# Masked multi-head attention followed by directional graph convolution with layer normalisation

A Trainium2 kernel in raw Bass, and a series of changes to it. Each change is traced through the code, then its result is given.

The first phase walks over the batches with one step per unit of head and row block, and software-pipelines the steps across the engines. TensorE computes scores, transposes and products into PSUM; VectorE adds `neg_adj` and takes row extrema, and ScalarE applies `Exp` in place in four rotating `probs` slots. The second phase runs graph convolution steps: TensorE forms feature similarities in the two `ps_u` banks, VectorE negates and scales them into `delta`, ScalarE exponentiates them, and further products mix the rows. Operands of the projections, the feature similarities and the products that mix the rows are split into a high and a low part, and three of their cross terms are summed. Order between engines, and between dependent instructions of one engine other than TensorE, comes from counting semaphores; most awaited values are computed from batch, step and row.

## The inputs

The reference program's inputs, by name, type and shape:

~~~text
x: float32 [16, 512, 384]
adj: float32 [16, 512, 512]
L0_gnn_Wq: float32 [384, 384]
L0_gnn_bq: float32 [384]
L0_gnn_Wk: float32 [384, 384]
L0_gnn_bk: float32 [384]
L0_gnn_Wv: float32 [384, 384]
L0_gnn_bv: float32 [384]
L0_gnn_beta: float32 []
L1_gnn_Wl: float32 [2, 384, 384]
L1_gnn_bl: float32 [2, 384]
L1_gnn_Ws: float32 [2, 384, 384]
L1_gnn_bs: float32 [2, 384]
L1_gnn_Wr: float32 [2, 384, 384]
L1_gnn_br: float32 [2, 384]
L1_gnn_ln_w: float32 [2, 384]
L1_gnn_ln_b: float32 [2, 384]
~~~

## The kernel

This version passes the check below. Parts that the changes do not touch are left out, as marked.

~~~python
import concourse.bass as bass
from concourse import mybir
from contextlib import ExitStack
F32 = mybir.dt.float32
F32R = mybir.dt.float32r
ALU = mybir.AluOpType
ACT = mybir.ActivationFunctionType
P = 128
MASKED = 9.0e15
LN_EPS = 1e-5
GCN_LN_EPS = 1e-12
GCN_SUM_EPS = 1e-10
def cols(t, size=P):
    return slice(t * size, (t + 1) * size)
TERMS = [(1, 0), (0, 1), (0, 0)]
def attention_phase(nc, x, adj, wq, bq, wk, bk, wv, bv, beta, x1_out):
    NB, N, D = x.shape
    H, HD = 12, 32
    R, C = N // P, D // P
    HG = P // HD
    G = H // HG
    UN = G * R * HG
    QSCALE = -1.0 / float(HD) ** 0.5
# ... lines 24 to 26 left out
    with ExitStack() as ctx:
        def sb(name, shape, dt=F32):
            return ctx.enter_context(nc.sbuf_tensor(name, shape, dt))
        def pb(name, shape):
            return ctx.enter_context(nc.psum_tensor(name, shape, F32))
        def sem(name):
            return ctx.enter_context(nc.semaphore(name))
# ... lines 34 to 52 left out
        STACKED = [(0, 2), (0, 3), (1, 2), (1, 3)]
# ... lines 54 to 76 left out
        h_hi_ready, h_lo_ready = sem("a_h_hi_ready"), sem("a_h_lo_ready")
        qk_mm, qk_hi, qk_lo = sem("a_qk_mm"), sem("a_qk_hi"), sem("a_qk_lo")
        stack_in = [sem(f"a_stack_in{t}") for t in range(G)]
        v_mm, v_ready = sem("a_v_mm"), sem("a_v_ready")
        scores_mm, shifted, exp_done = sem("a_scores_mm"), sem("a_shifted"), sem("a_exp_done")
        pt_mm, pt_by_act, pt_by_dve = sem("a_pt_mm"), sem("a_pt_by_act"), sem("a_pt_by_dve")
        pv_mm, ctx_t_ready = sem("a_pv_mm"), sem("a_ctx_t_ready")
        inv_ready, out_mm, out_scaled = sem("a_inv_ready"), sem("a_out_mm"), sem("a_out_scaled")
        x1_added, x1_stored = sem("a_x1_added"), sem("a_x1_stored")
        def by_dve(u):
            return u % 3 == 2
        def act_moved(u):
            return 2 * (u // 3) + min(u % 3 + 1, 2)
        def dve_moved(u):
            return (u + 1) // 3
        ACT_MOVES, DVE_MOVES = act_moved(UN - 1), dve_moved(UN - 1)
        def unit(u):
            return u // (R * HG), u // HG % R, (u // (R * HG)) * HG + u % HG
        DMAS_PER_GROUP = HG * len(STACKED)
        QK_STEPS = {1: 0, 2: 10}
        OUT_STEP = 6
        STATS_STEP, Z_STEP, HT_STEP = 18, 22, 25
        QK0_STEP = 28
        V_STEP = 34
        T_LAG, PV_LAG = 2, 7
        V_BANK = OUT_BANK = [2, 0, 1, 2]
        def walk(eng, body):
            body(0, 0, False, True, True)
            with eng.Fori(0, (NB - 2) // 2) as i:
                body(i * 2 + 1, 1, True, True, True)
                body(i * 2 + 2, 0, True, True, True)
            body(NB - 1, 1, True, True, False)
            body(NB, 0, True, False, False)
        block = ctx.enter_context(nc.Block())
        @block.sync
        def _(sp):
# ... lines 113 to 123 left out
            def stack_group(b, par, t):
# ... lines 125 to 129 left out
                for j in range(HG):
                    for s, (q, k) in enumerate(STACKED):
# ... lines 132 to 134 left out
                        ).then_inc(stack_in[t], 16)
            def body(b, par, prev, cur, nxt):
                c = b + 1
                if cur:
                    if prev:
                        sp.wait_ge(scores_mm, b * UN - UN + 2 * R * HG)
                        sp.sem_inc(settled_sp, 1)
                    stack_group(b, par, 1)
                if prev:
                    for r in range(R):
                        sp.wait_ge(x1_added, b * R - R + r + 1)
                        sp.sem_inc(settled_sp, 1)
                        sp.dma_start(x1_v[b - 1][:, r], x1_sb[:, r]).then_inc(x1_stored, 16)
                if nxt:
                    sp.sem_inc(settled_sp, 1)
                    sp.dma_start(x_sb[:, 1 - par], x_v[c]).then_inc(x_in, 16)
                    if prev:
                        sp.wait_ge(x1_stored, b * R * 16)
                        sp.sem_inc(settled_sp, 1)
                    sp.wait_ge(neg_ready, b + 1)
                    sp.sem_inc(settled_sp, 1)
                    sp.dma_start(adj_raw[:, :, :], adj_v[c]).then_inc(adj_in, 16)
                if cur:
                    if prev:
                        sp.wait_ge(scores_mm, b * UN)
                        sp.sem_inc(settled_sp, 1)
                    stack_group(b, par, 2)
                if nxt:
                    sp.wait_ge(scores_mm, b * UN + R * HG)
                    sp.sem_inc(settled_sp, 1)
                    stack_group(c, 1 - par, 0)
# ... lines 166 to 200 left out
            def body(b, par, prev, cur, nxt):
                if prev:
                    for r in range(R):
                        pool.wait_ge(out_scaled, b * R - R + r + 1)
                        pool.tensor_tensor(x1_sb[:, r], x1_sb[:, r], x_sb[:, 1 - par, r], ALU.add
                                           ).then_inc(x1_added, 1)
                if nxt:
                    prepare(b + 1, 1 - par, False)
# ... lines 209 to 211 left out
        def _(pe):
            def transpose_h(c, ch):
                for r in range(R):
                    last = nc.tensor.transpose(ps_mm[ch][:, cols(r)], z[:, r, cols(ch)], ident[:, :])
                last.then_inc(ht_mm, 1)
            def project_qk(t, m, ch):
                for n, (a, h) in enumerate(TERMS):
                    last = nc.tensor.matmul(ps_mm[m][:, :], w_part[a][:, m, ch, cols(t)], h_part[h][:, ch, :],
                                            start=(ch == 0 and n == 0), stop=(ch == C - 1 and n == 2))
                if ch == C - 1:
                    last.then_inc(qk_mm, 1)
            def project_v(r, ch):
                for n, (h, a) in enumerate(TERMS):
                    last = nc.tensor.matmul(ps_mm[V_BANK[r]][:, 0:D], h_part[h][:, ch, cols(r)],
                                            w_part[a][:, 2, ch, :],
                                            start=(ch == 0 and n == 0), stop=(ch == C - 1 and n == 2))
                if ch == C - 1:
                    last.then_inc(v_mm, 1)
            def v_bank_free(c, r):
                if r == 0:
                    pe.wait_ge(h_lo_ready, c * C + C)
                elif r == 3:
                    pe.wait_ge(v_ready, c * R + 1)
                else:
                    pe.wait_ge(qk_lo, c * 2 * G + r)
            def body(b, par, prev, cur, nxt):
                c = b + 1
                for n in range(UN if cur else PV_LAG + HG):
# ... lines 240 to 289 left out
                    if prev and OUT_STEP <= n < OUT_STEP + R:
# ... lines 291 to 299 left out
                        for t in range(G):
                            last = nc.tensor.transpose(ps_mm[OUT_BANK[r]][:, cols(t)], ctx_t[:, t, cols(r)], ident[:, :])
                        last.then_inc(out_mm, 1)
                    if nxt:
                        if HT_STEP <= n < HT_STEP + C:
# ... lines 305 to 338 left out
        def _(act):
            def relu_h(c, ch):
                act.wait_ge(ht_mm, c * C + ch + 1)
                act.activation(h_hi[:, ch, :], ps_mm[ch][:, :], ACT.Relu).then_inc(h_hi_ready, 1)
            def move_qk(b, par, t, m, prev):
                act.wait_ge(qk_mm, b * 2 * G + 2 * t + m + 1)
                if m == 0:
                    if t == 2:
                        act.wait_ge(stack_in[0], b * 16 * DMAS_PER_GROUP + 16 * DMAS_PER_GROUP)
                    elif prev:
                        act.wait_ge(stack_in[t + 1], b * 16 * DMAS_PER_GROUP)
                act.activation(qk_src[:, (par + t) % 2, 2 * m, :], ps_mm[m][:, :], ACT.Identity,
                               bias=bias_qk[:, m, t:t + 1]).then_inc(qk_hi, 1)
            def body(b, par, prev, cur, nxt):
                for n in range(UN if cur else PV_LAG):
                    for t, at in QK_STEPS.items():
                        if cur and n in (at + 3, at + 6):
                            move_qk(b, par, t, (n - at) // 3 - 1, prev)
                    if nxt:
                        if HT_STEP < n <= HT_STEP + C:
                            relu_h(b + 1, n - HT_STEP - 1)
                        if n in (QK0_STEP + 3, QK0_STEP + 6):
                            move_qk(b + 1, 1 - par, 0, (n - QK0_STEP) // 3 - 1, True)
                    if cur:
                        t, r, h = unit(n)
                        act.wait_ge(shifted, b * UN + n + 1)
                        act.activation(probs[:, n % 4, :], probs[:, n % 4, :], ACT.Exp, scale=-1.0,
                                       bias=neg_max[:, n:n + 1], accum_out=row_sum[:, par, r, h:h + 1]
                                       ).then_inc(exp_done, 1)
                    u = n - T_LAG
                    if not by_dve(u) and ((u >= 0 and cur) or (u < 0 and prev)):
                        act.wait_ge(pt_mm, b * UN + u + 1)
                        if u // HG >= 2 or prev:
                            act.wait_ge(pv_mm, b * G * R + u // HG - 1)
                        act.activation(probs_t[:, u % 8, :, :], ps_probs_t[u % 2][:, :].rearrange(
                            "p (k q) -> p k q", k=R), ACT.Copy).then_inc(pt_by_act, 1)
                    g = (n - 1 - PV_LAG) // HG
                    if (n - 1 - PV_LAG) % HG == 0 and g % R == R - 1 and ((g >= 0 and cur) or (g == -1 and prev)):
                        t = g % (G * R) // R
                        act.wait_ge(pv_mm, b * G * R + g + 1)
                        if g >= 0:
                            act.wait_ge(out_mm, b * R)
                        act.activation(ctx_t[:, t, :], ps_ctx[:, :], ACT.Copy).then_inc(ctx_t_ready, 1)
            for ch in range(C):
                relu_h(0, ch)
            act.wait_ge(setup, 7)
# ... lines 385 to 388 left out
        def _(dve):
# ... lines 390 to 392 left out
            def stats(c, par, r):
                if r == 0:
                    dve.wait_ge(x_in, c * 16 + 16)
                    dve.wait_ge(aggr_done, c * R)
                nc.vector.bn_stats(bn[:, r, :], x_sb[:, par, r]).then_inc(stats_done, 1)
            def aggregate(c, r):
                dve.wait_ge(stats_done, c * R + r + 1)
                if r == 0:
                    dve.wait_ge(z_ready, c * R)
                dve.sem_inc(settled_dve, 1)
                nc.vector.bn_aggr(mean_var[:, r, :], bn[:, r, :]).then_inc(aggr_done, 1)
            def normalise(c, par, r):
                dve.wait_ge(rstd_ready, c + 1)
                dve.wait_ge(ht_mm, c * C)
                nc.vector.tensor_scalar(z[:, r], x_sb[:, par, r], mean_var[:, r, 0:1], rstd[:, r:r + 1],
                                        ALU.subtract, ALU.mult).then_inc(z_ready, 1)
            def split_h(c, ch):
                dve.wait_ge(h_hi_ready, c * C + ch + 1)
                nc.vector.scalar_tensor_tensor(out=h_lo[:, ch, :], in0=ps_mm[ch][:, :], scalar=0.0,
                                               in1=h_hi[:, ch, :].bitcast(F32), op0=ALU.max, op1=ALU.subtract
                                               ).then_inc(h_lo_ready, 1)
            def split_qk(b, par, t, m):
                dve.wait_ge(qk_hi, b * 2 * G + 2 * t + m + 1)
                ring = (par + t) % 2
                nc.vector.scalar_tensor_tensor(out=qk_src[:, ring, 2 * m + 1, :], in0=ps_mm[m][:, :],
                                               scalar=bias_qk[:, m, t:t + 1],
                                               in1=qk_src[:, ring, 2 * m, :].bitcast(F32),
                                               op0=ALU.add, op1=ALU.subtract).then_inc(qk_lo, 1)
            def move_v(c, par, r, prev):
                dve.wait_ge(v_mm, c * R + r + 1)
                if prev:
                    dve.wait_ge(pv_mm, c * G * R - G * R)
                nc.vector.tensor_tensor(v_sb[:, par, r], ps_mm[V_BANK[r]][:, 0:D], bias_v[:, :], ALU.add
                                        ).then_inc(v_ready, 1)
            def body(b, par, prev, cur, nxt):
                c = b + 1
                for n in range(UN if cur else OUT_STEP + R + 1):
                    for t, at in QK_STEPS.items():
                        if cur and n in (at + 4, at + 7):
                            split_qk(b, par, t, (n - at - 1) // 3 - 1)
                    if prev and n == OUT_STEP - 1:
                        dve.wait_ge(exp_done, b * UN)
                        nc.vector.reciprocal(inv_sum[:, :, :], row_sum[:, 1 - par]).then_inc(inv_ready, 1)
                    if prev and OUT_STEP < n <= OUT_STEP + R:
                        r = n - OUT_STEP - 1
                        dve.wait_ge(out_mm, b * R - R + r + 1)
                        if r == 0:
                            dve.wait_ge(inv_ready, b)
                            if not cur:
                                dve.wait_ge(x1_stored, b * R * 16 - R * 16)
                        nc.vector.tensor_tensor(
                            x1_sb[:, r].rearrange("p (h d) -> p h d", d=HD),
                            ps_mm[OUT_BANK[r]][:, 0:D].rearrange("p (h d) -> p h d", d=HD),
                            inv_sum[:, r, :].unsqueeze(2).to_broadcast([P, H, HD]), ALU.mult
                        ).then_inc(out_scaled, 1)
                    if nxt:
                        for r in range(R):
                            if n == STATS_STEP + r // 2:
                                stats(c, 1 - par, r)
                        for r in range(R):
                            if n == STATS_STEP + 1 + r // 2:
                                aggregate(c, r)
                            if n == Z_STEP + r // 2:
                                normalise(c, 1 - par, r)
                        if HT_STEP + 1 < n <= HT_STEP + 1 + C:
                            split_h(c, n - HT_STEP - 2)
                        if n in (QK0_STEP + 4, QK0_STEP + 7):
                            split_qk(c, 1 - par, 0, (n - QK0_STEP - 1) // 3 - 1)
                        if n >= V_STEP + 3 and (n - V_STEP) % 3 == 0 and n <= V_STEP + 3 * R:
                            move_v(c, 1 - par, (n - V_STEP) // 3 - 1, prev)
                    if cur:
                        t, r, h = unit(n)
                        if n == 0:
                            dve.wait_ge(neg_ready, b + 1)
                        dve.wait_ge(scores_mm, b * UN + n + 1)
                        if prev or n >= 4:
                            dve.wait_ge(pt_mm, b * UN + n - 3)
                        dve.sem_inc(settled_dve, 1)
                        nc.vector.tensor_tensor_reduce(
                            out=probs[:, n % 4, :], in0=ps_scores[n % 2][:, :], in1=neg_adj[:, par, r],
                            scale=1.0, scalar=3.0e38, op0=ALU.add, op1=ALU.min,
                            accum_out=neg_max[:, n:n + 1]).then_inc(shifted, 1)
                    u = n - T_LAG
                    if by_dve(u) and ((u >= 0 and cur) or (-2 <= u < 0 and prev)):
                        dve.wait_ge(pt_mm, b * UN + u + 1)
                        if u // HG >= 2 or prev:
                            dve.wait_ge(pv_mm, b * G * R + u // HG - 1)
                        nc.vector.tensor_copy(probs_t[:, u % 8, :, :], ps_probs_t[u % 2][:, :].rearrange(
                            "p (k q) -> p k q", k=R)).then_inc(pt_by_dve, 1)
            for r in range(R):
                stats(0, 0, r)
            for r in range(R):
                aggregate(0, r)
            dve.wait_ge(weights_in, 48)
            dve.wait_ge(consts_in, 64)
            nc.vector.tensor_scalar(w_raw[:, 0], w_raw[:, 0], QSCALE, None, ALU.mult).then_inc(setup, 1)
            nc.vector.tensor_scalar(bias_qk[:, 0, :], bias_qk[:, 0, :], QSCALE, None, ALU.mult).then_inc(setup, 1)
            nc.vector.tensor_scalar(neg_beta[:, :], neg_beta[:, :], -1.0, None, ALU.mult).then_inc(setup, 1)
            for r in range(R):
                normalise(0, 0, r)
# ... lines 493 to 502 left out
            for r in range(R):
                move_v(0, 0, r, False)
            walk(dve, body)
def convolution_phase(nc, x1_in, adj, wl, bl, ws, bs, wr, br, gain, shift, out):
    NB, N, D = x1_in.shape
    L = wl.shape[0]
    R, C = N // P, D // P
    STEPS = 2 * L
    U_SCALE = 1.0 / float(D) ** 0.5
    x1_v = x1_in.rearrange("b (r p) d -> b p r d", p=P)
    out_v = out.rearrange("b (r p) d -> b p r d", p=P)
    adj_v = adj.rearrange("b (r p) n -> b p r n", p=P)
    with ExitStack() as ctx:
        def sb(name, shape, dt=F32):
            return ctx.enter_context(nc.sbuf_tensor(name, shape, dt))
        def pb(name, shape):
            return ctx.enter_context(nc.psum_tensor(name, shape, F32))
        def sem(name):
            return ctx.enter_context(nc.semaphore(name))
        LEFT, RIGHT, SELF = 0, 1, 2
# ... lines 523 to 536 left out
        h_lo = sb("b_h_lo", [P, C, N], F32R)
        h_part = [h_hi, h_lo]
        h_full = sb("b_h_full", [P, 2, N])
        bn_x = sb("b_bn_x", [P, R, 6])
        mv_x = sb("b_mv_x", [P, R, 2])
        var_x = sb("b_var_x", [P, R])
        rstd_x = sb("b_rstd_x", [P, R])
        adj_sb = sb("b_adj", [P, 2, R, N])
        delta = sb("b_delta", [P, R, N])
        neg_max = sb("b_neg_max", [P, R])
        exp_sum = sb("b_exp_sum", [P, R])
        delta_sum = sb("b_delta_sum", [P, R])
        diag = sb("b_diag", [P, R])
        diag_out = sb("b_diag_out", [P, P])
        denom = sb("b_denom", [P, 3, R])
        full = sb("b_full", [P, 4, D])
        rows = sb("b_rows", [P, 2, 2, R, D], F32R)
        own = sb("b_own", [P, R, D])
        at = sb("b_at", [P, R, 2, R, P], F32R)
# ... lines 556 to 568 left out
        const_made = sem("b_const_made")
        wt_mm, wt_hi, wt_lo = sem("b_wt_mm"), sem("b_wt_hi"), sem("b_wt_lo")
        x1_loaded = [sem(f"b_x1_loaded{q}") for q in range(2)]
        adj_loaded = [sem(f"b_adj_loaded{q}") for q in range(2)]
        stats_x, aggr_x = sem("b_stats_x"), sem("b_aggr_x")
        eps_x, rstd_x_ready = sem("b_eps_x"), sem("b_rstd_x_ready")
        z_ready, ht_mm = sem("b_z_ready"), sem("b_ht_mm")
        h_hi_ready, h_full_ready, h_lo_ready = sem("b_h_hi_ready"), sem("b_h_full_ready"), sem("b_h_lo_ready")
        u_mm, u_neg, exp_done = sem("b_u_mm"), sem("b_u_neg"), sem("b_exp_done")
        delta_ready, diag_ready = sem("b_delta_ready"), sem("b_diag_ready")
        denom_steps, denom_ready = sem("b_denom_steps"), sem("b_denom_ready")
        rows_mm, full_ready = sem("b_rows_mm"), sem("b_full_ready")
        rows_hi, rows_lo = sem("b_rows_hi"), sem("b_rows_lo")
        at_mm, at_hi, at_lo, at_diag_ready = sem("b_at_mm"), sem("b_at_hi"), sem("b_at_lo"), sem("b_at_diag_ready")
        mixed_mm, mixed_ready = sem("b_mixed_mm"), sem("b_mixed_ready")
        stats_m, aggr_m = sem("b_stats_m"), sem("b_aggr_m")
        var_ready, rstd_ready = sem("b_var_ready"), sem("b_rstd_ready")
        y_ready, y_gained, y_shifted, y_done = sem("b_y_ready"), sem("b_y_gained"), sem("b_y_shifted"), sem("b_y_done")
        stored = sem("b_stored")
        PRODUCTS = [(r, m) for r in range(R) for m in (LEFT, RIGHT, SELF)]
        SPLIT = [(r, m) for r in range(R) for m in (LEFT, RIGHT)]
        AT_AFTER = {4: 0, 6: 1, 8: 2, 10: 3}
        FEATURES_AFTER = {0: (0, 1), 1: (2,)}
        def walk(eng, pair):
            pair(0, False, True)
            with eng.Fori(1, NB // 2 - 1) as i:
                pair(i, True, True)
            pair(NB // 2 - 1, True, False)
# ... lines 597 to 602 left out
        MATRICES = [(l, m) for l in range(L) for m in range(3)]
        block = ctx.enter_context(nc.Block())
        @block.sync
        def _(sp):
# ... lines 607 to 609 left out
            for l in range(L):
                for m, v in enumerate((bl, br, bs)):
                    sp.dma_start(bias[:, l, m, :], v[l].partition_broadcast(P)).then_inc(consts_in, 16)
            sp.dma_start(gain_row[:, :], gain[L - 1].partition_broadcast(P)).then_inc(consts_in, 16)
            sp.dma_start(shift_row[:, :], shift[L - 1].partition_broadcast(P)).then_inc(consts_in, 16)
# ... lines 615 to 617 left out
            def load_x1(b, q, r):
                sp.dma_start(x1[:, q, r], x1_v[b][:, r]).then_inc(x1_loaded[q], 16)
            def load_adj(b, q):
                sp.dma_start(adj_sb[:, q], adj_v[b]).then_inc(adj_loaded[q], 16)
            def pair(i, leading, following):
                for q in range(2):
# ... lines 624 to 627 left out
                    for r in range(R):
# ... lines 629 to 631 left out
                        if following:
                            load_x1(i * 2 + 2 + q, q, r)
            sp.wait_ge(wt_mm, len(MATRICES) * C)
            for q in range(2):
                for r in range(R):
# ... lines 637 to 641 left out
        def _(pool):
# ... lines 643 to 653 left out
            def rstd_of_x(k):
                pool.wait_ge(aggr_x, k * R + R)
                pool.sem_inc(settled_pool, 1)
                pool.tensor_scalar(var_x[:, :], mv_x[:, :, 1], LN_EPS, None, ALU.add).then_inc(eps_x, 1)
                pool.wait_ge(eps_x, k + 1)
                pool.tensor_tensor(rstd_x[:, :], var_x[:, :], minus_half[:, :], ALU.pow
                                   ).then_inc(rstd_x_ready, 1)
# ... lines 661 to 672 left out
            def mask_diagonal(e, r):
                pool.wait_ge(at_hi, e * R + r + 1)
                pool.wait_ge(at_lo, e * R + r + 1)
                for side in (LEFT, RIGHT):
                    last = pool.tensor_tensor(at_diag[:, r, side, :, :], at[:, r, :, r, :].bitcast(F32),
                                              masks[:, side, :].unsqueeze(1).to_broadcast([P, 2, P]), ALU.mult)
                last.then_inc(at_diag_ready, 1)
            def rstd_of_mixed(e, r):
                pool.wait_ge(var_ready, e * R + r + 1)
                pool.tensor_tensor(rstd_m[:, r:r + 1], var_m[:, r:r + 1], minus_half[:, 0:1], ALU.pow
                                   ).then_inc(rstd_ready, 1)
            def affine(i, q, r):
                n = i * 2 * R + q * R + r + 1
                pool.wait_ge(y_ready, n)
                pool.tensor_tensor(y[:, r], y[:, r], gain_row[:, :], ALU.mult).then_inc(y_gained, 1)
                pool.wait_ge(y_gained, n)
                pool.tensor_tensor(y[:, r], y[:, r], shift_row[:, :], ALU.add).then_inc(y_shifted, 1)
            def split_rows(e, k):
                r, m = SPLIT[k]
                pool.wait_ge(rows_hi, e * len(SPLIT) + k + 1)
                pool.tensor_tensor(rows[:, m, 1, r, :], full[:, k % 4, :],
                                   rows[:, m, 0, r, :].bitcast(F32), ALU.subtract).then_inc(rows_lo, 1)
# ... lines 695 to 722 left out
        def _(pe):
            pe.wait_ge(const_made, 6)
            pe.wait_ge(weights_in, 16 * len(MATRICES))
            for n, tile in enumerate(raw):
                for c in range(C):
                    if n * C + c >= 2:
                        pe.wait_ge(wt_lo, n * C + c - 1)
                    for o in range(C):
                        last = nc.tensor.transpose(ps_rows[(n * C + c) % 2][:, cols(o)], tile[:, o, cols(c)],
                                                   ident[:, :])
                    last.then_inc(wt_mm, 1)
            def features(e, c, first=False):
                if c == 0:
                    pe.wait_ge(z_ready, e * R + R)
                if c < 2 and not first:
                    pe.wait_ge(at_hi, e * R - 1 + c)
                    pe.wait_ge(at_lo, e * R - 1 + c)
                if c == 2:
                    pe.wait_ge(h_lo_ready, e * C + 1)
                for r in range(R):
                    last = nc.tensor.transpose(ps_t[c % 2][:, cols(r)], z[:, r, cols(c)], ident[:, :])
                last.then_inc(ht_mm, 1)
            def similarities(e):
                pe.wait_ge(h_hi_ready, e * C + C)
                pe.wait_ge(h_lo_ready, e * C + C)
                for r in range(R):
                    pe.wait_ge(u_neg, e * R + max(r - 1, 0))
                    for c in range(C):
                        for n, (a, b) in enumerate(TERMS):
                            last = nc.tensor.matmul(ps_u[r % 2][:, :], h_part[a][:, c, cols(r)], h_part[b][:, c, :],
                                                    start=(c == 0 and n == 0), stop=(c == C - 1 and n == 2))
                    last.then_inc(u_mm, 1)
            def projections(e, l):
                for k, (r, m) in enumerate(PRODUCTS):
                    pe.wait_ge(full_ready, e * len(PRODUCTS) + max(k - 1, 0))
                    for c in range(C):
                        for n, (a, b) in enumerate(TERMS):
                            last = nc.tensor.matmul(ps_rows[k % 2][:, 0:D], h_part[a][:, c, cols(r)],
                                                    w_part[b][:, l, m, c, :],
                                                    start=(c == 0 and n == 0), stop=(c == C - 1 and n == 2))
                    last.then_inc(rows_mm, 1)
                    if k in AT_AFTER:
                        transpose_delta(e, AT_AFTER[k])
            def transpose_delta(e, r):
                pe.wait_ge(delta_ready, e * R + r + 1)
                if r >= 2:
                    pe.wait_ge(at_hi, e * R + r - 1)
                    pe.wait_ge(at_lo, e * R + r - 1)
                else:
                    pe.wait_ge(h_lo_ready, e * C + C)
                for k in range(R):
                    last = nc.tensor.transpose(ps_t[r % 2][:, cols(k)], delta[:, r, cols(k)], ident[:, :])
                last.then_inc(at_mm, 1)
            def mix(e, r):
                if r == 0:
                    pe.wait_ge(rows_lo, e * len(SPLIT) + len(SPLIT) - 1)
                if r == R - 1:
                    pe.wait_ge(rows_lo, e * len(SPLIT) + len(SPLIT))
                pe.wait_ge(at_diag_ready, e * R + r + 1)
                pe.wait_ge(mixed_ready, e * R + max(r - 1, 0))
                blocks = [(LEFT if k > r else RIGHT, k, at[:, r, :, k, :]) for k in range(R) if k != r]
                blocks += [(side, r, at_diag[:, r, side, :, :]) for side in (LEFT, RIGHT)]
                for j, (side, k, weights) in enumerate(blocks):
                    for n, (a, b) in enumerate(TERMS):
                        last = nc.tensor.matmul(ps_mixed[r % 2][:, 0:D], weights[:, a, :], rows[:, side, b, k, :],
                                                start=(j == 0 and n == 0),
                                                stop=(j == len(blocks) - 1 and n == 2))
                last.then_inc(mixed_mm, 1)
            def pair(i, leading, following):
                for s in range(STEPS):
# ... lines 793 to 804 left out
        def _(act):
            for k in range(len(MATRICES) * C):
                (l, m), c = MATRICES[k // C], k % C
                act.wait_ge(wt_mm, k + 1)
                act.activation(w_hi[:, l, m, c, :], ps_rows[k % 2][:, 0:D], ACT.Copy).then_inc(wt_hi, 1)
            act.wait_ge(consts_in, 16 * (3 * L + 4))
            def features(e, i, s):
                for c in range(C):
                    act.wait_ge(ht_mm, e * C + c + 1)
                    if s < 2:
                        act.activation(h_hi[:, c, :], ps_t[c % 2][:, :], ACT.Relu).then_inc(h_hi_ready, 1)
                    else:
                        act.wait_ge(h_lo_ready, e * C + max(c - 1, 0))
                        act.activation(h_full[:, c % 2, :], ps_t[c % 2][:, :], ACT.Relu,
                                       bias=shift_col[:, c:c + 1], scale=gain_col[:, c:c + 1]
                                       ).then_inc(h_full_ready, 1)
                        act.activation(h_hi[:, c, :], ps_t[c % 2][:, :], ACT.Relu,
                                       bias=shift_col[:, c:c + 1], scale=gain_col[:, c:c + 1]
                                       ).then_inc(h_hi_ready, 1)
            def exponentials(e, r):
                act.wait_ge(u_neg, e * R + r + 1)
                if r == 0:
                    act.wait_ge(denom_steps, e * 3)
                act.activation(delta[:, r, :], delta[:, r, :], ACT.Exp, scale=-1.0,
                               bias=neg_max[:, r:r + 1], accum_out=exp_sum[:, r:r + 1]
                               ).then_inc(exp_done, 1)
            def split_rows(e, k):
                r, m = SPLIT[k]
                act.wait_ge(full_ready, e * len(PRODUCTS) + PRODUCTS.index((r, m)) + 1)
                if k == 0:
                    act.wait_ge(mixed_mm, e * R)
                act.activation(rows[:, m, 0, r, :], full[:, k % 4, :], ACT.Copy).then_inc(rows_hi, 1)
            def split_weights(e, r):
                act.wait_ge(at_mm, e * R + r + 1)
                if r == 0:
                    act.wait_ge(mixed_mm, e * R)
                act.activation(at[:, r, 0], ps_t[r % 2][:, :].rearrange("p (k q) -> p k q", k=R),
                               ACT.Copy).then_inc(at_hi, 1)
            def pair(i, leading, following):
                for s in range(STEPS):
                    e = i * STEPS + s
                    for r in range(R):
                        exponentials(e, r)
                    for k in range(4):
                        split_rows(e, k)
                    split_weights(e, 0)
                    split_rows(e, 4)
                    split_weights(e, 1)
                    split_rows(e, 5)
                    split_weights(e, 2)
                    split_rows(e, 6)
                    split_weights(e, 3)
# ... lines 857 to 862 left out
        def _(dve):
# ... lines 864 to 869 left out
            def stats_of_x(i, q, r):
                if r == 0:
                    dve.wait_ge(x1_loaded[q], (i * R + R) * 16)
                nc.vector.bn_stats(bn_x[:, r, :], x1[:, q, r]).then_inc(stats_x, 1)
            def moments_of_x(i, q):
                k, e = i * 2 + q, i * STEPS + q
                dve.wait_ge(z_ready, e * R)
                for r in range(R):
                    dve.wait_ge(stats_x, k * R + r + 1)
                    dve.sem_inc(settled_dve, 1)
                    nc.vector.bn_aggr(mv_x[:, r, :], bn_x[:, r, :]).then_inc(aggr_x, 1)
            def scale_x(i, q, r):
                k, e = i * 2 + q, i * STEPS + q
                if r == 0:
                    dve.wait_ge(rstd_x_ready, k + 1)
                    dve.wait_ge(ht_mm, e * C)
                nc.vector.tensor_scalar(z[:, r], x1[:, q, r], mv_x[:, r, 0:1], rstd_x[:, r:r + 1],
                                        ALU.subtract, ALU.mult).then_inc(z_ready, 1)
            def split_features(e, s, c):
                dve.wait_ge(h_hi_ready, e * C + c + 1)
                if s < 2:
                    nc.vector.scalar_tensor_tensor(
                        out=h_lo[:, c, :], in0=ps_t[c % 2][:, :], scalar=0.0,
                        in1=h_hi[:, c, :].bitcast(F32), op0=ALU.max, op1=ALU.subtract).then_inc(h_lo_ready, 1)
                else:
                    nc.vector.tensor_tensor(h_lo[:, c, :], h_full[:, c % 2, :], h_hi[:, c, :].bitcast(F32),
                                            ALU.subtract).then_inc(h_lo_ready, 1)
            def negate_u(e, r):
                dve.wait_ge(u_mm, e * R + r + 1)
                dve.wait_ge(at_mm, e * R)
                dve.wait_ge(diag_ready, e * R)
                nc.vector.tensor_scalar(delta[:, r, :], ps_u[r % 2][:, :], -U_SCALE, None, ALU.mult, ALU.min,
                                        accum_out=neg_max[:, r:r + 1]).then_inc(u_neg, 1)
            def weigh(i, e, q, r):
                dve.wait_ge(exp_done, e * R + r + 1)
                if r == 0:
                    dve.wait_ge(adj_loaded[q], i * 16 + 16)
                    dve.wait_ge(denom_ready, e)
                nc.vector.tensor_tensor_reduce(out=delta[:, r, :], in0=delta[:, r, :], in1=adj_sb[:, q, r],
                                               scale=1.0, scalar=0.0, op0=ALU.mult, op1=ALU.add,
                                               accum_out=delta_sum[:, r:r + 1]).then_inc(delta_ready, 1)
            def take_diagonal(e, r):
                dve.wait_ge(delta_ready, e * R + r + 1)
                dve.wait_ge(diag_ready, e * R + r)
                dve.wait_ge(mixed_ready, e * R)
                nc.vector.tensor_tensor_reduce(out=diag_out[:, :], in0=delta[:, r, cols(r)], in1=ident[:, :],
                                               scale=1.0, scalar=0.0, op0=ALU.mult, op1=ALU.add,
                                               accum_out=diag[:, r:r + 1]).then_inc(diag_ready, 1)
            def add_bias(e, l, k):
                r, m = PRODUCTS[k]
                dve.wait_ge(rows_mm, e * len(PRODUCTS) + k + 1)
                if m == SELF:
                    dve.wait_ge(mixed_ready, e * R)
                    to = own[:, r, :]
                else:
                    n = SPLIT.index((r, m))
                    dve.wait_ge(rows_lo, e * len(SPLIT) + max(n - 3, 0))
                    to = full[:, n % 4, :]
                nc.vector.tensor_tensor(to, ps_rows[k % 2][:, 0:D], bias[:, l, m, :], ALU.add
                                        ).then_inc(full_ready, 1)
            def split_weights(e, r):
                dve.wait_ge(at_hi, e * R + r + 1)
                nc.vector.tensor_tensor(at[:, r, 1], ps_t[r % 2][:, :].rearrange(
                    "p (k q) -> p k q", k=R), at[:, r, 0].bitcast(F32), ALU.subtract).then_inc(at_lo, 1)
            def finish_mix(i, e, s, r):
                dve.wait_ge(mixed_mm, e * R + r + 1)
                dve.wait_ge(diag_ready, e * R + R)
                dve.wait_ge(full_ready, e * len(PRODUCTS) + len(PRODUCTS))
                if r == 0:
                    if s in (1, 2):
                        dve.wait_ge(z_ready, e * R + 2 * R)
                    else:
                        dve.wait_ge(y_ready, i * 2 * R + (R if s == 3 else 0))
                nc.vector.scalar_tensor_tensor(out=mixed[:, r], in0=own[:, r, :], scalar=diag[:, r:r + 1],
                                               in1=ps_mixed[r % 2][:, 0:D], op0=ALU.mult, op1=ALU.add
                                               ).then_inc(mixed_ready, 1)
            def stats_of_mixed(e, r):
                dve.wait_ge(mixed_ready, e * R + r + 1)
                dve.wait_ge(aggr_m, e * R)
                nc.vector.bn_stats(bn_m[:, r, :], mixed[:, r]).then_inc(stats_m, 1)
            def variance_of_mixed(e, r):
                dve.wait_ge(stats_m, e * R + r + 1)
                dve.sem_inc(settled_dve, 1)
                nc.vector.bn_aggr(mv_m[:, r, :], bn_m[:, r, :]).then_inc(aggr_m, 1)
                dve.wait_ge(aggr_m, e * R + r + 1)
                dve.wait_ge(denom_ready, e + 1)
                dve.wait_ge(rstd_ready, e * R)
                nc.vector.tensor_tensor(var_m[:, r:r + 1], mv_m[:, r, 1:2], denom[:, 2, r:r + 1], ALU.add
                                        ).then_inc(var_ready, 1)
            def scale_mixed(i, e, s, r):
# ... lines 960 to 966 left out
                nc.vector.tensor_scalar(to, mixed[:, r], mv_m[:, r, 0:1], rstd_m[:, r:r + 1],
                                        ALU.subtract, ALU.mult).then_inc(ready, 1)
            def add_residual(i, q, r):
                dve.wait_ge(y_shifted, i * 2 * R + q * R + r + 1)
                nc.vector.scalar_tensor_tensor(out=y[:, r], in0=y[:, r], scalar=0.0, in1=x1[:, q, r],
                                               op0=ALU.max, op1=ALU.add).then_inc(y_done, 1)
            def moments_of_mixed(i, e, s, r):
                finish_mix(i, e, s, r)
                stats_of_mixed(e, r)
                variance_of_mixed(e, r)
            def left_over(i, e, s):
                def last_scale():
                    scale_mixed(i, e, s, R - 1)
                left = [last_scale]
                if s >= 2:
                    left += [lambda r=r: add_residual(i, s - 2, r) for r in range(R)]
                return left + [lambda: None] * (R + 1 - len(left))
            def pair(i, leading, following):
                for s in range(STEPS):
# ... lines 986 to 989 left out
                        left = left_over(i - 1, e - 1, STEPS - 1)
                    else:
                        left = [lambda: None] * (R + 1)
                    negate_u(e, 0)
                    left[0]()
                    negate_u(e, 1)
                    weigh(i, e, q, 0)
                    negate_u(e, 2)
                    weigh(i, e, q, 1)
                    left[1]()
                    negate_u(e, 3)
                    weigh(i, e, q, 2)
                    add_bias(e, l, 0)
                    weigh(i, e, q, 3)
                    nxt = (i, 1) if s == 0 else (i + 1, 0) if s == STEPS - 1 and following else None
                    for k in range(1, len(PRODUCTS)):
                        add_bias(e, l, k)
                        if k <= R:
                            take_diagonal(e, k - 1)
                        if k < R:
# ... lines 1010 to 1043 left out
_INS = ["x", "adj", "L0_gnn_Wq", "L0_gnn_bq", "L0_gnn_Wk", "L0_gnn_bk", "L0_gnn_Wv", "L0_gnn_bv",
        "L0_gnn_beta", "L1_gnn_Wl", "L1_gnn_bl", "L1_gnn_Ws", "L1_gnn_bs", "L1_gnn_Wr", "L1_gnn_br",
        "L1_gnn_ln_w", "L1_gnn_ln_b"]
def kernel(**inputs):
# ... lines 1048 to 1053 left out
    for name in _INS:
# ... lines 1055 to 1057 left out
        args.append(nc.dram_tensor(f"in_{name}_dram", a.shape, _mybir.dt.from_np(a.dtype), kind="ExternalInput").ap())
    shape = arrays["in_x_dram"].shape
    x1 = nc.dram_tensor("x1_dram", shape, _mybir.dt.float32, kind="Internal").ap()
    out = nc.dram_tensor("out_0_dram", shape, _mybir.dt.float32, kind="ExternalOutput").ap()
# ... lines 1062 to 1066 left out
~~~

## The check

Each version is built for the chip and then run in the instruction-level simulator with its race detector on. The run must end, and the outputs must be finite and agree with the reference within bounds. A version can fail by a data race (a PSUM bank conflict among them), a semaphore race, a deadlock, NaN or inf, wrong values, a read of memory that it has not written, or a refusal by the build. The simulator fills memory that was never written with NaN and refuses most reads of bytes that still belong to an earlier tile.

## Change 1, to the kernel above

This one passes the check and is taken as given; a later change starts from it.

~~~diff
--- before.py
+++ after.py
@@ -509,6 +509,8 @@
     R, C = N // P, D // P
     STEPS = 2 * L
     U_SCALE = 1.0 / float(D) ** 0.5
+    U_FIRST = [min(r, R - 2) for r in range(R)]
+    U_COPIED = list(range(R - 2))
     x1_v = x1_in.rearrange("b (r p) d -> b p r d", p=P)
     out_v = out.rearrange("b (r p) d -> b p r d", p=P)
     adj_v = adj.rearrange("b (r p) n -> b p r n", p=P)
@@ -543,6 +545,7 @@
         rstd_x = sb("b_rstd_x", [P, R])
         adj_sb = sb("b_adj", [P, 2, R, N])
         delta = sb("b_delta", [P, R, N])
+        u_sb = sb("b_u", [P, len(U_COPIED), N])
         neg_max = sb("b_neg_max", [P, R])
         exp_sum = sb("b_exp_sum", [P, R])
         delta_sum = sb("b_delta_sum", [P, R])
@@ -575,6 +578,7 @@
         z_ready, ht_mm = sem("b_z_ready"), sem("b_ht_mm")
         h_hi_ready, h_full_ready, h_lo_ready = sem("b_h_hi_ready"), sem("b_h_full_ready"), sem("b_h_lo_ready")
         u_mm, u_neg, exp_done = sem("b_u_mm"), sem("b_u_neg"), sem("b_exp_done")
+        u_copied = sem("b_u_copied")
         delta_ready, diag_ready = sem("b_delta_ready"), sem("b_diag_ready")
         denom_steps, denom_ready = sem("b_denom_steps"), sem("b_denom_ready")
         rows_mm, full_ready = sem("b_rows_mm"), sem("b_full_ready")
~~~

## Change 2, on top of change 1

This one passes the check and is taken as given; later changes start from it.

~~~diff
--- before.py
+++ after.py
@@ -83,22 +83,25 @@
         pv_mm, ctx_t_ready = sem("a_pv_mm"), sem("a_ctx_t_ready")
         inv_ready, out_mm, out_scaled = sem("a_inv_ready"), sem("a_out_mm"), sem("a_out_scaled")
         x1_added, x1_stored = sem("a_x1_added"), sem("a_x1_stored")
+        DVE_UNITS = [2, 5, 8, 11, 14, 17, 20, 23, 26, 29, 32, 35, 38, 41, 44, 47]
         def by_dve(u):
-            return u % 3 == 2
+            return u % UN in DVE_UNITS
+        def dve_moved(u):
+            return sum(v <= u for v in DVE_UNITS) - sum(v - UN > u for v in DVE_UNITS)
         def act_moved(u):
-            return 2 * (u // 3) + min(u % 3 + 1, 2)
-        def dve_moved(u):
-            return (u + 1) // 3
+            return u + 1 - dve_moved(u)
         ACT_MOVES, DVE_MOVES = act_moved(UN - 1), dve_moved(UN - 1)
         def unit(u):
             return u // (R * HG), u // HG % R, (u // (R * HG)) * HG + u % HG
         DMAS_PER_GROUP = HG * len(STACKED)
         QK_STEPS = {1: 0, 2: 10}
         OUT_STEP = 6
-        STATS_STEP, Z_STEP, HT_STEP = 18, 22, 25
+        STATS_STEPS, AGGR_STEPS = [18, 18, 19, 19], [19, 19, 20, 20]
+        Z_STEPS = [22, 22, 23, 23]
+        HT_STEP = 25
         QK0_STEP = 28
         V_STEP = 34
-        T_LAG, PV_LAG = 2, 7
+        T_LAG, PV_LAG = 3, 7
         V_BANK = OUT_BANK = [2, 0, 1, 2]
         def walk(eng, body):
             body(0, 0, False, True, True)
@@ -359,12 +362,6 @@
                             relu_h(b + 1, n - HT_STEP - 1)
                         if n in (QK0_STEP + 3, QK0_STEP + 6):
                             move_qk(b + 1, 1 - par, 0, (n - QK0_STEP) // 3 - 1, True)
-                    if cur:
-                        t, r, h = unit(n)
-                        act.wait_ge(shifted, b * UN + n + 1)
-                        act.activation(probs[:, n % 4, :], probs[:, n % 4, :], ACT.Exp, scale=-1.0,
-                                       bias=neg_max[:, n:n + 1], accum_out=row_sum[:, par, r, h:h + 1]
-                                       ).then_inc(exp_done, 1)
                     u = n - T_LAG
                     if not by_dve(u) and ((u >= 0 and cur) or (u < 0 and prev)):
                         act.wait_ge(pt_mm, b * UN + u + 1)
@@ -372,6 +369,12 @@
                             act.wait_ge(pv_mm, b * G * R + u // HG - 1)
                         act.activation(probs_t[:, u % 8, :, :], ps_probs_t[u % 2][:, :].rearrange(
                             "p (k q) -> p k q", k=R), ACT.Copy).then_inc(pt_by_act, 1)
+                    if cur:
+                        t, r, h = unit(n)
+                        act.wait_ge(shifted, b * UN + n + 1)
+                        act.activation(probs[:, n % 4, :], probs[:, n % 4, :], ACT.Exp, scale=-1.0,
+                                       bias=neg_max[:, n:n + 1], accum_out=row_sum[:, par, r, h:h + 1]
+                                       ).then_inc(exp_done, 1)
                     g = (n - 1 - PV_LAG) // HG
                     if (n - 1 - PV_LAG) % HG == 0 and g % R == R - 1 and ((g >= 0 and cur) or (g == -1 and prev)):
                         t = g % (G * R) // R
@@ -447,12 +450,12 @@
                         ).then_inc(out_scaled, 1)
                     if nxt:
                         for r in range(R):
-                            if n == STATS_STEP + r // 2:
+                            if n == STATS_STEPS[r]:
                                 stats(c, 1 - par, r)
                         for r in range(R):
-                            if n == STATS_STEP + 1 + r // 2:
+                            if n == AGGR_STEPS[r]:
                                 aggregate(c, r)
-                            if n == Z_STEP + r // 2:
+                            if n == Z_STEPS[r]:
                                 normalise(c, 1 - par, r)
                         if HT_STEP + 1 < n <= HT_STEP + 1 + C:
                             split_h(c, n - HT_STEP - 2)
@@ -473,7 +476,7 @@
                             scale=1.0, scalar=3.0e38, op0=ALU.add, op1=ALU.min,
                             accum_out=neg_max[:, n:n + 1]).then_inc(shifted, 1)
                     u = n - T_LAG
-                    if by_dve(u) and ((u >= 0 and cur) or (-2 <= u < 0 and prev)):
+                    if by_dve(u) and ((u >= 0 and cur) or (-T_LAG <= u < 0 and prev)):
                         dve.wait_ge(pt_mm, b * UN + u + 1)
                         if u // HG >= 2 or prev:
                             dve.wait_ge(pv_mm, b * G * R + u // HG - 1)
@@ -825,6 +828,10 @@
                         act.activation(h_hi[:, c, :], ps_t[c % 2][:, :], ACT.Relu,
                                        bias=shift_col[:, c:c + 1], scale=gain_col[:, c:c + 1]
                                        ).then_inc(h_hi_ready, 1)
+            def copy_u(e, k):
+                act.wait_ge(u_mm, e * R + k + 1)
+                act.wait_ge(u_neg, e * R)
+                act.activation(u_sb[:, k, :], ps_u[k % 2][:, :], ACT.Copy).then_inc(u_copied, 1)
             def exponentials(e, r):
                 act.wait_ge(u_neg, e * R + r + 1)
                 if r == 0:
@@ -848,6 +855,8 @@
                 for s in range(STEPS):
                     e = i * STEPS + s
                     for r in range(R):
+                        if r in U_COPIED:
+                            copy_u(e, r)
                         exponentials(e, r)
                     for k in range(4):
                         split_rows(e, k)
@@ -899,10 +908,14 @@
                     nc.vector.tensor_tensor(h_lo[:, c, :], h_full[:, c % 2, :], h_hi[:, c, :].bitcast(F32),
                                             ALU.subtract).then_inc(h_lo_ready, 1)
             def negate_u(e, r):
-                dve.wait_ge(u_mm, e * R + r + 1)
+                if r in U_COPIED:
+                    dve.wait_ge(u_copied, e * len(U_COPIED) + r + 1)
+                else:
+                    dve.wait_ge(u_mm, e * R + r + 1)
                 dve.wait_ge(at_mm, e * R)
                 dve.wait_ge(diag_ready, e * R)
-                nc.vector.tensor_scalar(delta[:, r, :], ps_u[r % 2][:, :], -U_SCALE, None, ALU.mult, ALU.min,
+                u = u_sb[:, r, :] if r in U_COPIED else ps_u[r % 2][:, :]
+                nc.vector.tensor_scalar(delta[:, r, :], u, -U_SCALE, None, ALU.mult, ALU.min,
                                         accum_out=neg_max[:, r:r + 1]).then_inc(u_neg, 1)
             def weigh(i, e, q, r):
                 dve.wait_ge(exp_done, e * R + r + 1)
@@ -1000,8 +1013,8 @@
                     weigh(i, e, q, 0)
                     negate_u(e, 2)
                     weigh(i, e, q, 1)
+                    negate_u(e, 3)
                     left[1]()
-                    negate_u(e, 3)
                     weigh(i, e, q, 2)
                     add_bias(e, l, 0)
                     weigh(i, e, q, 3)
~~~

## Change 3, on top of change 2

~~~diff
--- before.py
+++ after.py
@@ -83,13 +83,12 @@
         pv_mm, ctx_t_ready = sem("a_pv_mm"), sem("a_ctx_t_ready")
         inv_ready, out_mm, out_scaled = sem("a_inv_ready"), sem("a_out_mm"), sem("a_out_scaled")
         x1_added, x1_stored = sem("a_x1_added"), sem("a_x1_stored")
-        DVE_UNITS = [2, 5, 8, 11, 14, 17, 20, 23, 26, 29, 32, 35, 38, 41, 44, 47]
         def by_dve(u):
-            return u % UN in DVE_UNITS
+            return u % 3 == 2
+        def act_moved(u):
+            return 2 * (u // 3) + min(u % 3 + 1, 2)
         def dve_moved(u):
-            return sum(v <= u for v in DVE_UNITS) - sum(v - UN > u for v in DVE_UNITS)
-        def act_moved(u):
-            return u + 1 - dve_moved(u)
+            return (u + 1) // 3
         ACT_MOVES, DVE_MOVES = act_moved(UN - 1), dve_moved(UN - 1)
         def unit(u):
             return u // (R * HG), u // HG % R, (u // (R * HG)) * HG + u % HG
@@ -753,11 +752,19 @@
                 pe.wait_ge(h_hi_ready, e * C + C)
                 pe.wait_ge(h_lo_ready, e * C + C)
                 for r in range(R):
-                    pe.wait_ge(u_neg, e * R + max(r - 1, 0))
+                    if r < 2:
+                        pe.wait_ge(u_neg, e * R)
+                    else:
+                        pe.wait_ge(u_copied, e * len(U_COPIED) + r - 1)
+                    first = U_FIRST[r] * P
                     for c in range(C):
                         for n, (a, b) in enumerate(TERMS):
-                            last = nc.tensor.matmul(ps_u[r % 2][:, :], h_part[a][:, c, cols(r)], h_part[b][:, c, :],
+                            last = nc.tensor.matmul(ps_u[r % 2][:, first:N], h_part[a][:, c, cols(r)],
+                                                    h_part[b][:, c, first:N],
                                                     start=(c == 0 and n == 0), stop=(c == C - 1 and n == 2))
+                    for k in range(U_FIRST[r]):
+                        pe.wait_ge(u_copied, e * len(U_COPIED) + k + 1)
+                        last = nc.tensor.transpose(ps_u[r % 2][:, cols(k)], u_sb[:, k, cols(r)], ident[:, :])
                     last.then_inc(u_mm, 1)
             def projections(e, l):
                 for k, (r, m) in enumerate(PRODUCTS):
~~~

The change restores the arithmetic forms of `by_dve`, `act_moved` and `dve_moved`, and makes `similarities` compute only columns from `U_FIRST[r]`, transposing the rest from `u_sb`. Two things are to be checked: whether the restored formulas agree with the replaced list for every `u`, negative ones included, and whether the `u_neg` and `u_copied` waits protect each `ps_u` bank until its readers finish.

The list held 2, 5, up to 47, and `UN` is 48, a multiple of 3. So `u % UN in DVE_UNITS` and `u % 3 == 2` pick the same integers; u = -1 gives 47 and 2. From 0 to 47 the count of `v <= u` is `(u + 1) // 3`. Below zero the old form subtracts the positions -1, -4, -7 that lie above u: -1 for u = -2 to -4, -2 for u = -5, as floor division gives. With u = 3a + s, `u + 1 - dve_moved(u)` is 2a + min(s + 1, 2). The forms agree for u from -48 to 47, which holds every u of the printed steps.

`negate_u` reads rows 0 and 1 from `u_sb`, so only `copy_u` reads them in `ps_u`. Row 2 waits for `u_copied` 2e + 1 and row 3 for 2e + 2. `copy_u(e, 1)` stands behind `exponentials(e, 0)`, whose `u_neg` wait needs copy 0, so these counts mean copies 0 and 1. `negate_u` reads rows 2 and 3, and the next rows 0 and 1 wait for all four `u_neg` increments. Each bank is rewritten after its only reader. The transposes wait for the copies that they read, and the next step's `copy_u` waits for a `u_mm` behind them, so `u_sb` is not refilled early.

Verdict: it passes the check.

Result: the version passed the check.

## Change 4, on top of change 2

~~~diff
--- before.py
+++ after.py
@@ -753,11 +753,19 @@
                 pe.wait_ge(h_hi_ready, e * C + C)
                 pe.wait_ge(h_lo_ready, e * C + C)
                 for r in range(R):
-                    pe.wait_ge(u_neg, e * R + max(r - 1, 0))
+                    if r < 2:
+                        pe.wait_ge(u_neg, e * R)
+                    else:
+                        pe.wait_ge(u_copied, e * len(U_COPIED) + r - 1)
+                    first = U_FIRST[r] * P
                     for c in range(C):
                         for n, (a, b) in enumerate(TERMS):
-                            last = nc.tensor.matmul(ps_u[r % 2][:, :], h_part[a][:, c, cols(r)], h_part[b][:, c, :],
+                            last = nc.tensor.matmul(ps_u[r % 2][:, first:N], h_part[a][:, c, cols(r)],
+                                                    h_part[b][:, c, first:N],
                                                     start=(c == 0 and n == 0), stop=(c == C - 1 and n == 2))
+                    for k in range(U_FIRST[r]):
+                        pe.wait_ge(u_copied, e * len(U_COPIED) + k + 1)
+                        last = nc.tensor.transpose(ps_u[r % 2][:, cols(k)], u_sb[:, k, cols(r)], ident[:, :])
                     last.then_inc(u_mm, 1)
             def projections(e, l):
                 for k, (r, m) in enumerate(PRODUCTS):
~~~

The change makes `similarities` multiply only the columns from `U_FIRST[r]`, transpose the remaining blocks from `u_sb`, and wait on `u_copied` in place of `u_neg` for rows 2 and 3. Two things are to be checked: whether `u_copied` shows that the last reader of the reused `ps_u` bank is done, and whether the waits among `similarities`, `copy_u` and `negate_u` form no cycle.

`negate_u` takes rows 0 and 1 from `u_sb`, so their only reader in `ps_u` is `copy_u`. Row 2 reuses `ps_u[0]` and waits for `u_copied` 2e + 1; row 3 reuses `ps_u[1]` and waits for 2e + 2. `copy_u(e, 1)` is issued behind `exponentials(e, 0)`, which waits for `u_neg` 4e + 1, which needs `u_copied` 2e + 1. The first count therefore means copy 0 and the second means copy 1. Rows 0 and 1 of the next step wait for all four `u_neg` increments, which cover `negate_u` of rows 2 and 3.

Among these three, row 0 waits only for the previous step's `u_neg`, and `copy_u(e, 0)` needs row 0's `u_mm`. Row 1's transpose needs copy 0. `negate_u(e, 0)` needs copy 0, `exponentials(e, 0)` needs that negation, and `copy_u(e, 1)` then needs row 1's `u_mm`. Row 2's transposes and row 3 need copies 0 and 1. `negate_u(e, 2)` already stood behind `negate_u(e, 1)`, which needs copy 1, so the new wait adds no backward edge. The chain runs one way and closes no circle. The next step's `copy_u` waits for a `u_mm` behind the transposes, so `u_sb` is not refilled early.

Verdict: it passes the check.

Result: the version passed the check.

## Change 5, on top of change 2

~~~diff
--- before.py
+++ after.py
@@ -754,10 +754,15 @@
                 pe.wait_ge(h_lo_ready, e * C + C)
                 for r in range(R):
                     pe.wait_ge(u_neg, e * R + max(r - 1, 0))
+                    first = U_FIRST[r] * P
                     for c in range(C):
                         for n, (a, b) in enumerate(TERMS):
-                            last = nc.tensor.matmul(ps_u[r % 2][:, :], h_part[a][:, c, cols(r)], h_part[b][:, c, :],
+                            last = nc.tensor.matmul(ps_u[r % 2][:, first:N], h_part[a][:, c, cols(r)],
+                                                    h_part[b][:, c, first:N],
                                                     start=(c == 0 and n == 0), stop=(c == C - 1 and n == 2))
+                    for k in range(U_FIRST[r]):
+                        pe.wait_ge(u_copied, e * len(U_COPIED) + k + 1)
+                        last = nc.tensor.transpose(ps_u[r % 2][:, cols(k)], u_sb[:, k, cols(r)], ident[:, :])
                     last.then_inc(u_mm, 1)
             def projections(e, l):
                 for k, (r, m) in enumerate(PRODUCTS):
~~~

The change makes `similarities` multiply only the columns from `U_FIRST[r]` and fill the earlier blocks by transposes from `u_sb` after waiting on `u_copied`, leaving the `u_neg` wait as it was. Two things are to be checked: whether the matmuls and transposes together give every column of each `ps_u` row its right value before `u_mm` rises, and whether `copy_u` refills `u_sb` only after those transposes.

`U_FIRST` is [0, 1, 2, 2], so the rows multiply columns from 0, 128, 256 and 256. The transposes fill 0, 1, 2 and 2 leading blocks, and together they cover all four blocks. Block k of row r comes from `u_sb[:, k, cols(r)]`, which is block (k, r). `TERMS` holds both (1, 0) and (0, 1), so the sum is symmetric and the transpose is block (r, k). Row k is copied before use, because `u_copied` 2e + k + 1 is awaited and copy 1 stands behind `exponentials(e, 0)`, which needs copy 0. The matmul group has ended before the transposes write their separate columns, and `u_mm` hangs on the last instruction of the row.

`copy_u(e + 1, k)` waits for `u_mm` 4(e + 1) + k + 1 and `u_neg` 4(e + 1). The Trainium skill's page "TensorE: Matmul & The Clock Gate" says matmuls complete in program order, so this `u_mm` follows step e's transposes. The `u_neg` count covers `negate_u` of rows 0 and 1, the other readers of `u_sb`. Within a step each of its two slots is written once, so no refill meets a pending read.

Verdict: it passes the check.

Result: the version passed the check.
